# A change to a kernel

A Trainium2 kernel in raw Bass. Each change is traced through the code before it is run; then its result is given, and at the end why.

## The inputs

The reference program's inputs, by name, type and shape:

~~~text
x: float32 [32, 32, 128]
cond_1024: float32 [32, 128]
L0_cond_Wx: float32 [128, 128]
L0_cond_Wh: float32 [128, 128]
L0_cond_b: float32 [128]
L0_ffn_norm_scale: float32 [128]
L0_ffn_wg: float32 [128, 16]
L0_ffn_bg: float32 [16]
L0_ffn_w1: float32 [16, 128, 256]
L0_ffn_b1: float32 [16, 256]
L0_ffn_w2: float32 [16, 128, 128]
L0_ffn_b2: float32 [16, 128]
~~~

## The kernel

This version passes the check below.

~~~python
import concourse.bass as bass
from concourse import mybir
from contextlib import ExitStack
def adaln_rnn_moe_kernel(nc, wx_x, small, bg, w1, w2, b2, out):
    F32 = mybir.dt.float32
    F32R = mybir.dt.float32r
    U32 = mybir.dt.uint32
    ALU = mybir.AluOpType
    ACT = mybir.ActivationFunctionType
    AX = mybir.AxisListType
    H, E, _, I = w1.shape
    D = wx_x.shape[0]
    NTOK = wx_x.shape[1] - H
    N, T = 32, NTOK // 32
    P = 128
    W = 512
    K = 4
    LIMIT, EPS = 7.0, 1e-05
    TL = P // N
    NT = NTOK // P
    NG = 4
    EG = E // NG
    NP = E // 2
    CHUNKS = [2, 2, 4]
    NC = len(CHUNKS)
    TILE0 = [sum(CHUNKS[:c]) for c in range(NC + 1)]
    EXPERTS = [W // (n * P) for n in CHUNKS]
    UNIT0 = [sum(E // r for r in EXPERTS[:c]) for c in range(NC + 1)]
    NU = UNIT0[NC]
    GAP = 1
    WARM, WARM_START = 512, 6
    LAG = 6
    POOL_LAG = 3
    ACT_DEPTH, SUM_DEPTH = 8, 6
    GROUP0 = list(range(CHUNKS[0])) + list(range(CHUNKS[0], NT + 1, 2))
    W1_DVE, W1_LOW_DVE = 2, 3
    XW_AT = [0, 3, 0, 1, 2, 1, 2, 3]
    XW_GAP = {3: 5, 4: 3, 6: 4, 7: 6}
    NQ = NT // 2
    PW = 2 * P
    FIRST = UNIT0[NC - 1]
    SPLIT = list(range(FIRST, NU - 4))
    SPLIT_RUNS = [[u for u in SPLIT if u // 4 == k] for k in sorted({u // 4 for u in SPLIT})]
    W2_HIGH, W2_LOW = [13, 14, 17], [16, 17, 18]
    SPLIT_DEPTH = 3
    DVE_PRODUCT = list(range(FIRST + 4, NU, 2))
    STEP_SLOTS = 2
    W1_AT = TL + 1
    HEAD = TL * CHUNKS[0]
    STATS = [None] + [(TL * 2 * (q + 1) - 1 - HEAD) // STEP_SLOTS + 1 for q in range(1, NQ)]
    RSTD = [None] + [v + 1 for v in STATS[1:]]
    POWER = [None, STATS[1] - 1] + STATS[2:]
    GATES = [0] + [v + 2 for v in STATS[1:]]
    GATES_T = [v + 1 for v in GATES[:-1]] + [None]
    LAST_T = GATES[-1] + 2
    ADD_H = 3
    GATE_HALF = [2, 0, 1, 2]
    GATE_GROUPS = 4
    EQ = E // GATE_GROUPS
    GR = 5 * E
    LOW_AT = 32
    ctx = ExitStack()
    with ctx:
        def sb(name, shape, dt=F32):
            return ctx.enter_context(nc.sbuf_tensor(name, shape, dt))
        def pb(name):
            return ctx.enter_context(nc.psum_tensor(name, [P, W], F32))
        def sem(name):
            return ctx.enter_context(nc.semaphore(name))
        wx_x_sb = sb("wx_x_sb", [D, H + NT * P])
        wx_sb, xT = wx_x_sb[:, 0:H], wx_x_sb[:, H:H + NT * P]
        SM = small.shape[1]
        small_h = sb("small_h", [P, SM + T * N])
        wh_sb = small_h[:, 0:H]
        b_col = small_h[:, H:H + 2]
        b1_sb = small_h[:, H + 2:H + 2 + 2 * E]
        wg_sb = small_h[:, H + 2 + 2 * E:H + 2 + 3 * E]
        hT = small_h[:, SM - N:SM + T * N]
        bg_sb = sb("bg_sb", [P, E])
        b2_sb = sb("b2_sb", [GR, H])
        b2_w = sb("b2_w", [GR, H], F32R)
        w1_sb = sb("w1_sb", [H, E, 2, I])
        w2_sb = sb("w2_sb", [P, E, H])
        warm = nc.const_aps.tensor(1.0, [P, WARM], mybir.dt.bfloat16)
        ident = sb("ident", [P, P])
        zeros = sb("zeros", [P, P])
        ones = sb("ones", [P, 1])
        neg_half = sb("neg_half", [P, 1])
        euler = sb("euler", [P, 2, K - 1])
        limit_col = sb("limit_col", [P, 1])
        iota_e = sb("iota_e", [P, E])
        wg_scaled = sb("wg_scaled", [H, E])
        lim_b1a = sb("lim_b1a", [P, E])
        one_b1b = sb("one_b1b", [P, E])
        w1_hi = sb("w1_hi", [H, E, 2, P], F32R)
        w1_lo = sb("w1_lo", [H, E, 2, P], F32R)
        sq = sb("sq", [H, NT * P])
        xn = sb("xn", [H, NT * P])
        xn_hi = sb("xn_hi", [H, NT * P], F32R)
        xn_lo = sb("xn_lo", [H, NT * P], F32R)
        meansq = sb("meansq", [P, NT])
        rstd = sb("rstd", [P, NT])
        raw = sb("raw", [P, NT, E])
        logits = sb("logits", [P, NT, E])
        top = sb("top", [P, NT, 8])
        top_i = sb("top_i", [P, NT, 8], U32)
        top_f = sb("top_f", [P, NT, K])
        diff = sb("diff", [P, NT, K])
        expo = sb("expo", [P, NT, K])
        den = sb("den", [P, NT])
        inv = sb("inv", [P, NT])
        hot = sb("hot", [P, NT, E, K])
        gate_sum = sb("gate_sum", [P, NT, E])
        gates_w = sb("gates_w", [P, NT, 6 * E])
        gT = sb("gT", [E, NT * P])
        gS = sb("gS", [GR, NT * P], F32R)
        gate_rows = nc.dram_tensor("gate_rows", [NQ, E, PW], F32)
        gate_cols = sb("gate_cols", [P, 3, E, PW])
        lin = sb("lin", [P, 2, W])
        act = sb("act", [P, ACT_DEPTH, W])
        actg = sb("actg", [P, SUM_DEPTH, W])
        act_hi = sb("act_hi", [P, SPLIT_DEPTH, W], F32R)
        act_lo = sb("act_lo", [P, SPLIT_DEPTH, W], F32R)
        w2_hi = sb("w2_hi", [P, len(SPLIT), H], F32R)
        w2_lo = sb("w2_lo", [P, len(SPLIT), H], F32R)
        yT = sb("yT", [P, NT * P])
        psA = [pb("psA0"), pb("psA1")]
        psB = [pb("psB0"), pb("psB1")]
        psX, psY, psR, psM = pb("psX"), pb("psY"), pb("psR"), pb("psM")
        wx_x0_loaded = sem("wx_x0_loaded")
        small_loaded = sem("small_loaded")
        x1_loaded = sem("x1_loaded")
        x_loaded = sem("x_loaded")
        bg_loaded = sem("bg_loaded")
        b2_loaded = sem("b2_loaded")
        w1_loaded = [sem(f"w1_loaded{g}") for g in range(NG)]
        w2_loaded = [sem(f"w2_loaded{g}") for g in range(NG)]
        ident_ready = sem("ident_ready")
        consts_ready = sem("consts_ready")
        b1_ready = sem("b1_ready")
        wg_ready = sem("wg_ready")
        w1_ready = sem("w1_ready")
        w1_half_ready = sem("w1_half_ready")
        w1_hi_ready = sem("w1_hi_ready")
        m_mm = sem("m_mm")
        sum1_mm = sem("sum1_mm")
        raw_mm = sem("raw_mm")
        raw_read = sem("raw_read")
        m_read = sem("m_read")
        step_mm = sem("step_mm")
        step_done = sem("step_done")
        sq_ready = sem("sq_ready")
        mean_ready = sem("mean_ready")
        xh_ready = sem("xh_ready")
        rstd_ready = sem("rstd_ready")
        xn_hi_ready = sem("xn_hi_ready")
        xn_ready = sem("xn_ready")
        top_ready = sem("top_ready")
        index_ready = sem("index_ready")
        hot_ready = sem("hot_ready")
        inv_ready = sem("inv_ready")
        scale_done = sem("scale_done")
        rows_written = sem("rows_written")
        cols_loaded = [[sem(f"cols_loaded{q}_{k}") for k in range(GATE_GROUPS)] for q in range(NQ)]
        gates_mm = sem("gates_mm")
        gT_ready = sem("gT_ready")
        gS_ready = sem("gS_ready")
        b2_ready = sem("b2_ready")
        a_mm = sem("a_mm")
        b_mm = sem("b_mm")
        y_mm = sem("y_mm")
        y_done = sem("y_done")
        relu_done = sem("relu_done")
        swish_done = sem("swish_done")
        lin_done = sem("lin_done")
        act_done = sem("act_done")
        actg_done = sem("actg_done")
        actg_tail = sem("actg_tail")
        actg_dve = sem("actg_dve")
        act_hi_ready = sem("act_hi_ready")
        act_lo_ready = sem("act_lo_ready")
        w2_hi_ready = sem("w2_hi_ready")
        w2_lo_ready = sem("w2_lo_ready")
        yT_ready = sem("yT_ready")
        stored = sem("stored")
        dve_chain = sem("dve_chain")
        pool_chain = sem("pool_chain")
        block = ctx.enter_context(nc.Block())
        def cols(c):
            return slice(TILE0[c] * P, TILE0[c + 1] * P)
        def tiles(c):
            return slice(TILE0[c], TILE0[c + 1])
        def group_tiles(g):
            return range(GROUP0[g], GROUP0[g + 1])
        def group_cols(g, at=0):
            return slice(at + GROUP0[g] * P, at + GROUP0[g + 1] * P)
        def last_group(c):
            return GROUP0.index(TILE0[c + 1]) - 1
        def pair_tiles(q):
            return range(2 * q, 2 * q + 2)
        def pair_group(q):
            return GROUP0.index(2 * q + 2) - 1
        def first_pair(c):
            return TILE0[c] // 2
        def unit(u):
            c = max(k for k in range(NC) if UNIT0[k] <= u)
            return c, (u - UNIT0[c]) * EXPERTS[c], EXPERTS[c]
        def part(c, k):
            return slice(k * CHUNKS[c] * P, (k + 1) * CHUNKS[c] * P)
        def width(u):
            c, e0, r = unit(u)
            return r * CHUNKS[c] * P
        def pieces(u):
            h = W // 2
            return [slice(0, h), slice(h, W)] if u == NU - 1 else [slice(0, width(u))]
        def w2_run(i):
            run = SPLIT_RUNS[i]
            k = SPLIT.index(run[0])
            return slice(k, k + len(run)), slice(run[0] - FIRST, run[-1] + 1 - FIRST)
        def split_slot(u):
            return u + LAG - (1 if u < NU - LAG else 2)
        def wait_product(eng, u):
            if u in DVE_PRODUCT:
                eng.wait_ge(actg_dve, DVE_PRODUCT.index(u) + 1)
            else:
                eng.wait_ge(actg_done, u + 1 - len([b for b in DVE_PRODUCT if b < u]))
        def y_bank(c):
            return psY if c == 0 else psR
        def y_end(k):
            o = [slice(0, PW), slice(PW, W)][k]
            return o, (psM if k else psY)[:, 0:o.stop - o.start]
        def gate_block(u, o):
            c, e0, r = unit(u)
            k = GATE_HALF[first_pair(c)]
            if r > 1:
                return gate_cols[:, k, e0:e0 + r, :]
            return gate_cols[:, k + o.start // PW:k + o.stop // PW, e0, :]
        def by_pair(t):
            return t.rearrange("p (r n) -> p r n", n=PW)
        def gates_here(eng, u):
            c, e0, r = unit(u)
            for q in range(first_pair(c), first_pair(c + 1)):
                for k in range(e0 // EQ, (e0 + r - 1) // EQ + 1):
                    eng.wait_ge(cols_loaded[q][k], 16)
        def w1_low_count(p, a):
            return p + 1 if p < W1_LOW_DVE else 2 * (p - W1_LOW_DVE) + a + 1
        def steps_at(u, slot):
            t = HEAD + STEP_SLOTS * u + slot
            return [t] if slot < STEP_SLOTS and t < T else []
        def xw_cols(j, n):
            k = XW_AT[j]
            return (psX if j == 1 else psY if j in (0, 3, 4) else psR)[:, k * P:(k + n) * P]
        def step_psum(t):
            k = t % TL
            return xw_cols(t // TL, 1)[:, k * N:(k + 1) * N]
        def at(table, v):
            return [k for k, w in enumerate(table) if w is not None and w == v]
        def psM_turn(what):
            order = [("stats", 0), ("rstd", 0), ("rstd", 1)]
            later = []
            for q in range(1, NQ):
                g = pair_group(q)
                later += [(STATS[q], 1, ("stats", g)), (RSTD[q], 2, ("rstd", g))]
            order += [k[2] for k in sorted(later, key=lambda k: k[:2])]
            return order.index(what) + 1
        def store(eng, o, ps=slice(0, P)):
            eng.dma_start(out[ps, o], yT[ps, o]).then_inc(stored, 16)
        @block.sync
        def _(sp):
            sp.dma_start(wx_x_sb[:, 0:H + P], wx_x[:, 0:H + P]).then_inc(wx_x0_loaded, 16)
            sp.dma_start(wx_x_sb[:, H + P:H + 3 * P], wx_x[:, H + P:H + 3 * P]).then_inc(x1_loaded, 16)
            sp.dma_start(wx_x_sb[:, H + 3 * P:], wx_x[:, H + 3 * P:]).then_inc(x_loaded, 16)
            for g in range(NG):
                ge = slice(g * EG, (g + 1) * EG)
                sp.dma_start(w1_sb[:, ge, :, :], w1[:, ge, :, :]).then_inc(w1_loaded[g], 16)
                if g == 1:
                    sp.dma_start(bg_sb[:, :], bg.partition_broadcast(P)).then_inc(bg_loaded, 16)
            for g in range(NG):
                ge = slice(g * EG, (g + 1) * EG)
                sp.dma_start(w2_sb[:, ge, :], w2[:, ge, :]).then_inc(w2_loaded[g], 16)
            def spread_gates(q):
                qc = slice(q * PW, (q + 1) * PW)
                sp.wait_ge(gT_ready, q + 1)
                sp.dma_start(gate_rows[q, :, :], gT[:, qc]).then_inc(rows_written, 16)
                sp.wait_ge(rows_written, 16 * (q + 1))
                if GATE_HALF[q] in GATE_HALF[:q]:
                    sp.wait_ge(actg_done, UNIT0[1])
                for k in range(GATE_GROUPS):
                    es = slice(k * EQ, (k + 1) * EQ)
                    sp.dma_start(gate_cols[:, GATE_HALF[q], es, :],
                                 gate_rows[q, es, :].partition_broadcast(P)).then_inc(cols_loaded[q][k], 16)
            for q in range(NQ):
                spread_gates(q)
            for c in range(NC - 1):
                sp.wait_ge(yT_ready, c + 1)
                store(sp, cols(c))
            for k in range(2):
                o = slice((NT - 4 + 2 * k) * P, (NT - 2 + 2 * k) * P)
                sp.wait_ge(yT_ready, NC + k)
                store(sp, o, slice(0, P) if k == 0 else slice(0, P // 2))
            sp.wait_ge(stored, 16 * (NC + 2))
        @block.gpsimd
        def _(pool):
            chain = [0]
            def link(ins):
                chain[0] += 1
                ins.then_inc(pool_chain, 1)
                pool.wait_ge(pool_chain, chain[0])
            link(nc.gpsimd.memset(zeros[:, :], 0.0))
            nc.gpsimd.affine_select(out=ident[:, :], in_=zeros[:, :], compare_op=ALU.not_equal, fill=1.0, base=0,
                                    pattern=[[-1, P]], channel_multiplier=1).then_inc(ident_ready, 1)
            nc.gpsimd.memset(ones[:, :], 1.0)
            nc.gpsimd.memset(neg_half[:, :], -0.5)
            nc.gpsimd.memset(euler[:, :, :], 2.718281828459045)
            nc.gpsimd.memset(limit_col[:, :], LIMIT)
            nc.gpsimd.memset(expo[:, :, 0:1], 1.0)
            nc.gpsimd.memset(gates_w[:, :, :], 0.0)
            nc.gpsimd.iota(iota_e[:, :], pattern=[[1, E]], base=0, channel_multiplier=0,
                           allow_small_or_imprecise_dtypes=True).then_inc(consts_ready, 1)
            pool.wait_ge(consts_ready, 1)
            def power_rstd(g):
                ts = group_tiles(g)
                if g == 1:
                    pool.wait_ge(mean_ready, 1)
                else:
                    pool.wait_ge(m_read, psM_turn(("stats", g)))
                nc.gpsimd.tensor_tensor(rstd[:, ts.start:ts.stop], meansq[:, ts.start:ts.stop],
                                        neg_half[:, :].to_broadcast([P, len(ts)]), ALU.pow).then_inc(rstd_ready, 1)
            def power_expo(q):
                tq = slice(2 * q, 2 * q + 2)
                pool.wait_ge(top_ready, q + 1)
                chain[0] += 1
                nc.gpsimd.tensor_tensor(expo[:, tq, 1:K], euler[:, :, :], diff[:, tq, 1:K],
                                        ALU.pow).then_inc(pool_chain, 1)
            def place_expo(q):
                pool.wait_ge(pool_chain, chain[0])
                pool.wait_ge(index_ready, q + 1)
                tq = slice(2 * q, 2 * q + 2)
                nc.gpsimd.tensor_tensor(hot[:, tq, :, :], hot[:, tq, :, :],
                                        expo[:, tq, :].rearrange("p j (o k) -> p j o k", o=1)
                                        .to_broadcast([P, 2, E, K]), ALU.mult).then_inc(hot_ready, 1)
            def xn_low(g):
                pool.wait_ge(xn_hi_ready, g + 1)
                pool.wait_ge(m_read, psM_turn(("rstd", g)))
                nc.gpsimd.tensor_tensor(xn_lo[:, group_cols(g)], xn[:, group_cols(g)],
                                        xn_hi[:, group_cols(g)].bitcast(F32), ALU.subtract).then_inc(xn_ready, 1)
            def w1_low(p, a):
                pool.wait_ge(w1_hi_ready, 2 * (p - W1_DVE) + a + 1)
                pe_ = slice(2 * p, 2 * p + 2)
                nc.gpsimd.tensor_tensor(w1_lo[:, pe_, a, :], w1_sb[:, pe_, a, :], w1_hi[:, pe_, a, :].bitcast(F32),
                                        ALU.subtract).then_inc(w1_half_ready, 1)
            def add_residuals(q):
                qc = slice(q * PW, (q + 1) * PW)
                pool.wait_ge(step_done, 2 * TL * (q + 1))
                pool.wait_ge(x_loaded if q else x1_loaded, 16)
                nc.gpsimd.tensor_tensor(xT[:, qc], xT[:, qc], hT[:, N + q * PW:N + (q + 1) * PW],
                                        ALU.add).then_inc(xh_ready, 1)
            def gate_product(u):
                pool.wait_ge(act_done, u + 1)
                gates_here(pool, u)
                if u >= SUM_DEPTH:
                    pool.wait_ge(y_mm, u - SUM_DEPTH + 1)
                w = slice(0, width(u))
                nc.gpsimd.tensor_tensor(by_pair(actg[:, u % SUM_DEPTH, w]), by_pair(act[:, u % ACT_DEPTH, w]),
                                        gate_block(u, w), ALU.mult).then_inc(actg_done, 1)
            def act_low(u):
                i = SPLIT.index(u)
                pool.wait_ge(act_hi_ready, i + 1)
                if i >= SPLIT_DEPTH:
                    pool.wait_ge(y_mm, SPLIT[i - SPLIT_DEPTH] + 1)
                nc.gpsimd.tensor_tensor(act_lo[:, i % SPLIT_DEPTH, :], actg[:, u % SUM_DEPTH, :],
                                        act_hi[:, i % SPLIT_DEPTH, :].bitcast(F32), ALU.subtract).then_inc(act_lo_ready, 1)
            def w2_low(i):
                to, es = w2_run(i)
                pool.wait_ge(w2_hi_ready, i + 1)
                nc.gpsimd.tensor_tensor(w2_lo[:, to, :], w2_sb[:, es, :], w2_hi[:, to, :].bitcast(F32),
                                        ALU.subtract).then_inc(w2_lo_ready, 1)
            power_rstd(0)
            power_rstd(1)
            power_expo(0)
            place_expo(0)
            for p in range(W1_LOW_DVE, NP):
                for a in range(2):
                    w1_low(p, a)
            for v in range(NU - 1 + POOL_LAG):
                for q in at(RSTD, v - 1):
                    xn_low(pair_group(q))
                for q in at(POWER, v):
                    power_rstd(pair_group(q))
                for q in at(RSTD, v):
                    power_expo(q)
                    place_expo(q)
                for i in at(W2_LOW, v):
                    w2_low(i)
                if v >= POOL_LAG and v - POOL_LAG not in DVE_PRODUCT:
                    gate_product(v - POOL_LAG)
                for u in SPLIT:
                    if split_slot(u) == v:
                        act_low(u)
                for q in at(GATES, v - 1):
                    add_residuals(q)
        @block.scalar
        def _(acte):
            acte.dma_start(small_h[:, 0:SM], small).then_inc(small_loaded, 16)
            acte.dma_start(b2_sb[:, :], b2).then_inc(b2_loaded, 16)
            acte.wait_ge(ident_ready, 1)
            nc.scalar.activation(act[:, 0, 0:1], zeros[:, 0:1], ACT.Gelu_apprx_sigmoid)
            def tanh(t):
                acte.wait_ge(step_mm, t + 1)
                nc.scalar.activation(hT[:, (t + 1) * N:(t + 2) * N], step_psum(t), ACT.Tanh,
                                     bias=b_col[:, 0:1]).then_inc(step_done, 1)
            def w1_high(k):
                p, a = k // 2, k % 2
                pe_ = slice(2 * p, 2 * p + 2)
                acte.wait_ge(w1_loaded[2 * p // EG], 16)
                nc.scalar.activation(w1_hi[:, pe_, a, :], w1_sb[:, pe_, a, :], ACT.Copy).then_inc(w1_hi_ready, 1)
            def square(g):
                acte.wait_ge(step_done, TL * GROUP0[g + 1])
                nc.scalar.activation(sq[:, group_cols(g)], hT[:, group_cols(g, N)], ACT.Square).then_inc(sq_ready, 1)
            def scale_gates(q):
                acte.wait_ge(inv_ready, q + 1)
                for j in pair_tiles(q):
                    last = nc.scalar.activation(
                        gates_w[:, j, :].rearrange("p (a b e) -> p a b e", a=3, b=2)[:, :, 0, :],
                        gate_sum[:, j, :].rearrange("p (a e) -> p a e", a=1).to_broadcast([P, 3, E]),
                        ACT.Copy, scale=inv[:, j:j + 1])
                last.then_inc(scale_done, 1)
            def copy_gates(q):
                acte.wait_ge(gates_mm, q + 1)
                qc = slice(q * PW, (q + 1) * PW)
                nc.scalar.activation(gT[:, qc], psX[0:E, 0:PW], ACT.Copy).then_inc(gT_ready, 1)
            def act_high(u):
                i = SPLIT.index(u)
                wait_product(acte, u)
                if i >= SPLIT_DEPTH:
                    acte.wait_ge(y_mm, SPLIT[i - SPLIT_DEPTH] + 1)
                nc.scalar.activation(act_hi[:, i % SPLIT_DEPTH, :], actg[:, u % SUM_DEPTH, :],
                                     ACT.Copy).then_inc(act_hi_ready, 1)
            def w2_high(i):
                to, es = w2_run(i)
                for g in range(NG):
                    acte.wait_ge(w2_loaded[g], 16)
                nc.scalar.activation(w2_hi[:, to, :], w2_sb[:, es, :], ACT.Copy).then_inc(w2_hi_ready, 1)
            acte.wait_ge(small_loaded, 16)
            for t in range(HEAD):
                tanh(t)
                if t == TL:
                    square(0)
                elif t == HEAD - 1:
                    square(1)
                elif t >= W1_AT:
                    w1_high(2 * W1_DVE + t - W1_AT)
            acte.wait_ge(consts_ready, 1)
            for k in range(2 * W1_DVE + HEAD - 1 - W1_AT, 2 * NP):
                w1_high(k)
            for u in range(NU):
                c, e0, r = unit(u)
                for k in SPLIT:
                    if split_slot(k) == u:
                        act_high(k)
                if u == 0:
                    acte.wait_ge(b1_ready, 1)
                acte.wait_ge(a_mm, u + 1)
                for k in range(r):
                    if k == 1 and u < LAG:
                        for t in steps_at(u, 0):
                            tanh(t)
                    o = part(c, k)
                    last = nc.scalar.activation(psA[u % 2][:, o], psA[u % 2][:, o], ACT.Relu, scale=-1.0,
                                                bias=lim_b1a[:, e0 + k:e0 + k + 1])
                last.then_inc(relu_done, 1)
                if u >= LAG:
                    for t in steps_at(u, 0):
                        tanh(t)
                for q in range(1, NQ):
                    if GATES[q] + 1 == u:
                        scale_gates(q)
                acte.wait_ge(relu_done, u + 1)
                w = width(u)
                nc.scalar.activation(psA[u % 2][:, 0:w], psA[u % 2][:, 0:w], ACT.Gelu_apprx_sigmoid, scale=-1.0,
                                     bias=limit_col[:, :]).then_inc(swish_done, 1)
                for t in steps_at(u, 1):
                    tanh(t)
                if u == GATES[0]:
                    scale_gates(0)
                for q in at(GATES_T, u):
                    copy_gates(q)
                if u == LAST_T:
                    copy_gates(NQ - 1)
                for q in at(STATS, u + 1):
                    square(pair_group(q))
                for i in at(W2_HIGH, u):
                    w2_high(i)
            acte.wait_ge(yT_ready, NC + 1)
            store(acte, slice((NT - 2) * P, NT * P), slice(P // 2, P))
        @block.vector
        def _(dve):
            chain = [0]
            def link(ins):
                chain[0] += 1
                ins.then_inc(dve_chain, 1)
                dve.wait_ge(dve_chain, chain[0])
            def stats(g):
                ts = group_tiles(g)
                n = len(ts)
                if g == 1:
                    dve.wait_ge(sum1_mm, 1)
                else:
                    dve.wait_ge(m_mm, psM_turn(("stats", g)))
                mean = nc.vector.tensor_scalar(meansq[:, ts.start:ts.stop], (psX if g == 1 else psM)[:, 0:n], 1.0 / H, EPS,
                                               ALU.mult, ALU.add)
                if g < CHUNKS[0]:
                    mean.then_inc(mean_ready if g else m_read, 1)
                else:
                    copy_raw(ts, psM).then_inc(m_read, 1)
            def copy_raw(ts, bank):
                return nc.vector.tensor_copy(raw[:, ts.start:ts.stop, :], bank[:, 16:16 + len(ts) * E]
                                             .rearrange("p (j e) -> p j e", e=E))
            def normalise(g):
                m = psM_turn(("rstd", g))
                dve.wait_ge(m_mm, m)
                h, n = hT[:, group_cols(g, N)], psM[:, 0:len(group_tiles(g)) * P]
                nc.vector.scalar_tensor_tensor(xn_hi[:, group_cols(g)], h, b_col[:, 1:2], n, ALU.mult,
                                               ALU.mult).then_inc(xn_hi_ready, 1)
                nc.vector.scalar_tensor_tensor(xn[:, group_cols(g)], h, b_col[:, 1:2], n, ALU.mult,
                                               ALU.mult).then_inc(m_read, 1)
                if g >= CHUNKS[0]:
                    return
                dve.wait_ge(m_read, m)
                dve.wait_ge(xn_hi_ready, g + 1)
                nc.vector.tensor_tensor(xn_lo[:, group_cols(g)], xn[:, group_cols(g)],
                                        xn_hi[:, group_cols(g)].bitcast(F32), ALU.subtract).then_inc(xn_ready, 1)
            def mark(ins):
                chain[0] += 1
                ins.then_inc(dve_chain, 1)
            def settled():
                dve.wait_ge(dve_chain, chain[0])
            def route_logits(q):
                dve.wait_ge(rstd_ready, pair_group(q) + 1)
                for j in pair_tiles(q):
                    last = nc.vector.scalar_tensor_tensor(logits[:, j, :], raw[:, j, :], rstd[:, j:j + 1], bg_sb[:, :],
                                                          ALU.mult, ALU.add)
                mark(last)
            def route_top(q):
                settled()
                for j in pair_tiles(q):
                    last = nc.vector.max(top[:, j, :], logits[:, j, :])
                mark(last)
            def route_index(q):
                settled()
                ts = slice(2 * q, 2 * q + 2)
                nc.vector.tensor_tensor(diff[:, ts, :], top[:, ts, 0:K], top[:, ts, 0:1].to_broadcast([P, 2, K]),
                                        ALU.subtract).then_inc(top_ready, 1)
                for j in pair_tiles(q):
                    last = nc.vector.max_index(top_i[:, j, :], top[:, j, :], logits[:, j, :])
                mark(last)
            def route_float(q):
                settled()
                mark(nc.vector.tensor_copy(top_f[:, 2 * q:2 * q + 2, :], top_i[:, 2 * q:2 * q + 2, 0:K]))
            def route_hot(q):
                settled()
                ts = slice(2 * q, 2 * q + 2)
                nc.vector.tensor_tensor(
                    hot[:, ts, :, :],
                    iota_e[:, :].rearrange("p (a e o) -> p a e o", a=1, o=1).to_broadcast([P, 2, E, K]),
                    top_f[:, ts, :].rearrange("p j (o k) -> p j o k", o=1).to_broadcast([P, 2, E, K]),
                    ALU.is_equal).then_inc(index_ready, 1)
            def gates_sum(q):
                dve.wait_ge(hot_ready, q + 1)
                ts = slice(2 * q, 2 * q + 2)
                nc.vector.tensor_reduce(gate_sum[:, ts, :], hot[:, ts, :, :], AX.X, ALU.add)
                mark(nc.vector.tensor_reduce(den[:, ts], expo[:, ts, :], AX.X, ALU.add))
            def gates_inverse(q):
                settled()
                nc.vector.reciprocal(inv[:, 2 * q:2 * q + 2], den[:, 2 * q:2 * q + 2]).then_inc(inv_ready, 1)
            def gates_halves(q):
                dve.wait_ge(gT_ready, q + 1)
                low, qc = slice(LOW_AT, LOW_AT + E), slice(q * PW, (q + 1) * PW)
                mark(nc.vector.tensor_copy(gS[:, qc], psX[0:GR, 0:PW]))
                settled()
                nc.vector.tensor_tensor(gS[low, qc], psX[low, 0:PW], gS[low, qc].bitcast(F32),
                                        ALU.subtract).then_inc(gS_ready, 1)
            def close_gates(q):
                gates_sum(q)
                gates_inverse(q)
            def b2_parts():
                dve.wait_ge(b2_loaded, 16)
                mark(nc.vector.tensor_copy(b2_w[:, :], b2_sb[:, :]))
                settled()
                low = slice(GR - E, GR)
                nc.vector.tensor_tensor(b2_w[low, :], b2_sb[low, :], b2_w[low, :].bitcast(F32),
                                        ALU.subtract).then_inc(b2_ready, 1)
            def w1_halves(p):
                pe_ = slice(2 * p, 2 * p + 2)
                if p < W1_DVE:
                    dve.wait_ge(w1_loaded[2 * p // EG], 16)
                    mark(nc.vector.tensor_copy(w1_hi[:, pe_, :, :], w1_sb[:, pe_, :, :]))
                    settled()
                else:
                    dve.wait_ge(w1_hi_ready, 2 * (p - W1_DVE) + 2)
                nc.vector.tensor_tensor(w1_lo[:, pe_, :, :], w1_sb[:, pe_, :, :], w1_hi[:, pe_, :, :].bitcast(F32),
                                        ALU.subtract).then_inc(w1_ready, 1)
            def add_h(c):
                dve.wait_ge(y_mm, UNIT0[c + 1])
                dve.wait_ge(xh_ready, first_pair(c + 1))
                nc.vector.tensor_tensor(yT[:, cols(c)], xT[:, cols(c)], y_bank(c)[:, 0:CHUNKS[c] * P],
                                        ALU.add).then_inc(yT_ready, 1)
            dve.wait_ge(small_loaded, 16)
            nc.vector.tensor_scalar(wg_scaled[:, :], wg_sb, b_col[:, 1:2], None, ALU.mult).then_inc(wg_ready, 1)
            nc.vector.tensor_scalar(lim_b1a[:, :], b1_sb[:, 0:E], -1.0, LIMIT, ALU.mult, ALU.add)
            nc.vector.tensor_scalar(one_b1b[:, :], b1_sb[:, E:2 * E], 1.0, None, ALU.add).then_inc(b1_ready, 1)
            b2_parts()
            w1_halves(0)
            stats(0)
            w1_halves(1)
            normalise(0)
            stats(1)
            dve.wait_ge(raw_mm, 1)
            copy_raw(pair_tiles(0), psB[0]).then_inc(raw_read, 1)
            dve.wait_ge(consts_ready, 1)
            dve.wait_ge(bg_loaded, 16)
            dve.wait_ge(raw_read, 1)
            route_logits(0)
            normalise(1)
            route_top(0)
            route_index(0)
            route_float(0)
            route_hot(0)
            w1_halves(W1_DVE)
            for v in range(NU):
                for c in range(NC - 1):
                    if v == UNIT0[c + 1] + LAG + (ADD_H if c == 0 else 0):
                        add_h(c)
                for q in at(RSTD, v - 1):
                    normalise(pair_group(q))
                if v < NU:
                    c, e0, r = unit(v)
                    dve.wait_ge(b_mm, v + 1)
                    for k in range(r):
                        o = part(c, k)
                        last = nc.vector.tensor_scalar(lin[:, v % 2, o], psB[v % 2][:, o],
                                                       one_b1b[:, e0 + k:e0 + k + 1], LIMIT + 1.0, ALU.add, ALU.min)
                    last.then_inc(lin_done, 1)
                for q in at(STATS, v):
                    stats(pair_group(q))
                for q in at(GATES, v):
                    close_gates(q)
                if v < NU:
                    dve.wait_ge(lin_done, v + 1)
                    dve.wait_ge(swish_done, v + 1)
                    w = width(v)
                    if v in DVE_PRODUCT:
                        to = psX[:, 0:w]
                    else:
                        to = act[:, v % ACT_DEPTH, 0:w]
                        if v >= ACT_DEPTH and v - ACT_DEPTH not in DVE_PRODUCT:
                            wait_product(dve, v - ACT_DEPTH)
                    nc.vector.scalar_tensor_tensor(to, lin[:, v % 2, 0:w], 1.0 - LIMIT,
                                                   psA[v % 2][:, 0:w], ALU.max, ALU.mult).then_inc(act_done, 1)
                    if v in DVE_PRODUCT:
                        dve.wait_ge(act_done, v + 1)
                        gates_here(dve, v)
                        dve.wait_ge(y_mm, v - SUM_DEPTH + 1)
                        nc.vector.tensor_tensor(by_pair(actg[:, v % SUM_DEPTH, 0:w]), by_pair(psX[:, 0:w]),
                                                gate_block(v, slice(0, w)), ALU.mult).then_inc(actg_dve, 1)
                for q in at(GATES_T, v - 1):
                    gates_halves(q)
                if v == LAST_T + 1:
                    gates_halves(NQ - 1)
                for q in at(RSTD, v):
                    route_logits(q)
                    route_top(q)
                    route_index(q)
                    route_float(q)
                    route_hot(q)
            u = NU - 1
            dve.wait_ge(act_done, NU)
            gates_here(dve, u)
            dve.wait_ge(y_mm, u - SUM_DEPTH + 1)
            for o in pieces(u):
                nc.vector.tensor_tensor(by_pair(actg[:, u % SUM_DEPTH, o]), by_pair(act[:, u % ACT_DEPTH, o]), gate_block(u, o),
                                        ALU.mult).then_inc(actg_tail, 1)
            dve.wait_ge(xh_ready, NQ)
            for k in range(2):
                dve.wait_ge(y_done, k + 1)
                o, y = y_end(k)
                o = slice((NT - 4) * P + o.start, (NT - 4) * P + o.stop)
                nc.vector.tensor_tensor(yT[:, o], xT[:, o], y, ALU.add).then_inc(yT_ready, 1)
        @block.tensor
        def _(pe):
            def turn(what):
                if psM_turn(what) > 1:
                    pe.wait_ge(m_read, psM_turn(what) - 1)
            def x_wx(j, n, start=True):
                pe.wait_ge(x_loaded if j > 2 else x1_loaded if j else wx_x0_loaded, 16)
                nc.tensor.matmul(xw_cols(j, n), wx_sb, xT[:, j * P:(j + n) * P], start=start, stop=True,
                                 skip_group_check=True)
            def step(t):
                if t:
                    pe.wait_ge(step_done, t)
                nc.tensor.matmul(step_psum(t), wh_sb, hT[:, t * N:(t + 1) * N], start=False, stop=True,
                                 skip_group_check=True).then_inc(step_mm, 1)
            def sums(g):
                pe.wait_ge(sq_ready, g + 1)
                if g != 1:
                    turn(("stats", g))
                bank = psX if g == 1 else psM
                for k, j in enumerate(group_tiles(g)):
                    last = nc.tensor.matmul(bank[:, k:k + 1], sq[:, j * P:(j + 1) * P], ones[:, :], start=True, stop=True)
                return last
            def raw_logits(ts, bank):
                for j in ts:
                    k = j % 2
                    last = nc.tensor.matmul(bank[:, 16 + k * E:16 + (k + 1) * E], hT[:, N + j * P:N + (j + 1) * P],
                                            wg_scaled[:, :], start=True, stop=True)
                return last
            def lay_rstd(g):
                pe.wait_ge(rstd_ready, g + 1)
                turn(("rstd", g))
                for k, j in enumerate(group_tiles(g)):
                    last = nc.tensor.transpose(psM[:, k * P:(k + 1) * P], rstd[:, j:j + 1].to_broadcast([P, P]),
                                               ident[:, :])
                last.then_inc(m_mm, 1)
            def keep_warm(n, w=WARM):
                for _ in range(n):
                    nc.tensor.matmul(psA[1][:, 0:w], warm[:, 0:P], warm[:, 0:w], start=True, stop=True)
            def transpose_gates(q):
                pe.wait_ge(scale_done, q + 1)
                if q:
                    pe.wait_ge(gS_ready, q)
                for k, j in enumerate(pair_tiles(q)):
                    last = nc.tensor.transpose(psX[0:GR, k * P:(k + 1) * P], gates_w[:, j, 0:GR], ident[:, :])
                last.then_inc(gates_mm, 1)
            def up(u, a, bank, done):
                c, e0, r = unit(u)
                passes = ((w1_hi, xn_hi), (w1_lo, xn_hi), (w1_hi, xn_lo))
                order = [(k, m) for k in range(r) for m in range(3)]
                first, end = [(k, 0) for k in range(r)], [(k, 2) for k in range(r)]
                if u == 0 and a == 0:
                    order = sorted(order, key=lambda km: km[1] == 2)
                    first, end = order[:1], order[-1:]
                for k, m in order:
                    if m == 2 and k == 0 and a == 0 and u == UNIT0[c]:
                        pe.wait_ge(xn_ready, last_group(c) + 1)
                    w, x_part = passes[m]
                    last = nc.tensor.matmul(bank[:, part(c, k)], w[:, e0 + k, a, :], x_part[:, cols(c)],
                                            start=((k, m) in first), stop=((k, m) in end))
                last.then_inc(done, 1)
            def y_parts(c):
                if c < NC - 1:
                    return [(slice(0, CHUNKS[c] * P), y_bank(c)[:, 0:CHUNKS[c] * P])]
                return [y_end(k) for k in range(2)]
            def down(u):
                c, e0, r = unit(u)
                n = CHUNKS[c] * P
                if u == UNIT0[c]:
                    if c == 0:
                        pe.wait_ge(b2_ready, 1)
                    elif c == 1:
                        pe.wait_ge(step_done, T)
                    else:
                        pe.wait_ge(yT_ready, 1)
                        pe.wait_ge(m_read, psM_turn(("rstd", pair_group(NQ - 1))))
                    pe.wait_ge(gS_ready, first_pair(c + 1))
                    for o, y in y_parts(c):
                        nc.tensor.matmul(y, b2_w[:, :], gS[:, cols(c)][:, o], start=True, stop=False)
                if u in SPLIT:
                    i = SPLIT.index(u)
                    pe.wait_ge(w2_lo_ready, [u in run for run in SPLIT_RUNS].index(True) + 1)
                    passes = ((w2_hi, act_hi), (w2_lo, act_hi), (w2_hi, act_lo))
                    for m, (w, x_part) in enumerate(passes):
                        if m == 2:
                            pe.wait_ge(act_lo_ready, i + 1)
                        else:
                            pe.wait_ge(act_hi_ready, i + 1)
                        for o, y in y_parts(c):
                            last = nc.tensor.matmul(y, w[:, i, :], x_part[:, i % SPLIT_DEPTH, o], start=False, stop=False)
                    last.then_inc(y_mm, 1)
                    return
                wait_product(pe, u)
                if c == 0:
                    pe.wait_ge(w2_loaded[(e0 + r - 1) // EG], 16)
                for k in range(r):
                    for o, y in y_parts(c):
                        a = part(c, k) if r > 1 else o
                        last = nc.tensor.matmul(y, w2_sb[:, e0 + k, :], actg[:, u % SUM_DEPTH, a],
                                                start=False, stop=(e0 + k == E - 1))
                last.then_inc(y_mm, 1)
            def down_half(u, k):
                c, e0, r = unit(u)
                o, y = y_end(k)
                if u < NU - 1:
                    wait_product(pe, u)
                else:
                    pe.wait_ge(actg_tail, 2)
                ins = nc.tensor.matmul(y, w2_sb[:, e0, :], actg[:, u % SUM_DEPTH, o],
                                       start=False, stop=(u == NU - 1))
                if u == NU - 1:
                    ins.then_inc(y_done, 1)
            keep_warm(WARM_START)
            x_wx(0, 1)
            pe.wait_ge(small_loaded, 16)
            for t in range(HEAD):
                step(t)
                if t == TL + 1:
                    pe.wait_ge(consts_ready, 1)
                    sums(0).then_inc(m_mm, 1)
                elif t == HEAD - 1:
                    lay_rstd(0)
                if t in XW_GAP:
                    x_wx(XW_GAP[t], 1, start=False)
                if t in (0, 1):
                    x_wx(t + 1, 1)
                keep_warm(GAP)
                if t == HEAD - 1:
                    keep_warm(GAP)
            sums(1).then_inc(sum1_mm, 1)
            pe.wait_ge(wg_ready, 1)
            raw_logits(range(0, 2), psB[0]).then_inc(raw_mm, 1)
            x_wx(7, 1, start=False)
            keep_warm(GAP)
            lay_rstd(1)
            keep_warm(2 * GAP)
            for v in range(NU):
                c, e0, r = unit(v)
                if c == 0:
                    pe.wait_ge(w1_ready if v < W1_LOW_DVE else w1_half_ready, w1_low_count(v, 0))
                if v == UNIT0[c]:
                    pe.wait_ge(xn_hi_ready, last_group(c) + 1)
                if v >= 2:
                    pe.wait_ge(act_done, v - 1)
                up(v, 0, psA[v % 2], a_mm)
                if v < LAG:
                    for t in steps_at(v, 0):
                        step(t)
                if v >= 2:
                    pe.wait_ge(lin_done, v - 1)
                if v == 0:
                    pe.wait_ge(raw_read, 1)
                if W1_LOW_DVE <= v < UNIT0[1]:
                    pe.wait_ge(w1_half_ready, w1_low_count(v, 1))
                up(v, 1, psB[v % 2], b_mm)
                if v >= LAG:
                    for t in steps_at(v, 0):
                        step(t)
                if v < LAG:
                    for q in at(GATES_T, v):
                        transpose_gates(q)
                for q in at(STATS, v):
                    sums(pair_group(q))
                    raw_logits(pair_tiles(q), psM).then_inc(m_mm, 1)
                if v == LAST_T:
                    transpose_gates(NQ - 1)
                if v >= LAG:
                    down(v - LAG)
                    for q in at(GATES_T, v):
                        transpose_gates(q)
                for t in steps_at(v, 1):
                    step(t)
                for q in at(RSTD, v):
                    lay_rstd(pair_group(q))
            rest = range(SPLIT[-1] + 1, NU)
            for u in range(NU - LAG, rest.start):
                down(u)
            for u in rest:
                down_half(u, 0)
            for u in rest:
                down_half(u, 1)
def kernel(**inputs):
    import numpy as _np
    import concourse.bacc as _bacc
    from concourse import mybir as _mybir
    from concourse.bass_utils import run_bass_kernel_spmd as _run
    nc = _bacc.Bacc("TRN2", target_bir_lowering=False, num_devices=1)
    f = {k.split("_", 1)[1] if k.startswith("L0_") else k: _np.asarray(v) for k, v in inputs.items()}
    N, T, D = f["x"].shape
    w1 = f["ffn_w1"].reshape(f["ffn_w1"].shape[:2] + (-1, 2))
    b1 = f["ffn_b1"]
    laid = {
        "wx_x": _np.concatenate([f["cond_Wx"], f["x"].transpose(2, 1, 0).reshape(D, T * N)], axis=1),
        "small": _np.concatenate([f["cond_Wh"], f["cond_b"][:, None], f["ffn_norm_scale"][:, None], b1[:, 0::2].T,
                                  b1[:, 1::2].T, f["ffn_wg"], f["cond_1024"].T], axis=1),
        "bg": f["ffn_bg"],
        "w1": w1.transpose(1, 0, 3, 2),
        "w2": f["ffn_w2"].transpose(1, 0, 2),
        "b2": _np.tile(f["ffn_b2"], (5, 1)),
    }
    arrays, args = {}, []
    for name, a in laid.items():
        a = _np.ascontiguousarray(a)
        arrays[f"in_{name}"] = a
        args.append(nc.dram_tensor(f"in_{name}", a.shape, _mybir.dt.from_np(a.dtype), kind="ExternalInput").ap())
    out = nc.dram_tensor("out", (D, T * N), _mybir.dt.float32, kind="ExternalOutput").ap()
    adaln_rnn_moe_kernel(nc, *args, out)
    r = _run(nc, [arrays], core_ids=[0])
    return _np.ascontiguousarray(r.results[0]["out"].reshape(D, T, N).transpose(2, 1, 0))
~~~

## The check

Each version is built for the chip and then run in the instruction-level simulator with its race detector on. The run must end, and the outputs must be finite and agree with the reference within bounds. A version can fail by a data race, a semaphore race, a deadlock, NaN or inf, wrong values, a read of memory that it has not written, or a refusal by the build. The simulator fills memory that was never written with NaN and refuses most reads of bytes that still belong to an earlier tile.

## Change 1, to the kernel above

~~~diff
--- before.py
+++ after.py
@@ -42,6 +42,11 @@
     SPLIT = list(range(FIRST, NU - 4))
     SPLIT_RUNS = [[u for u in SPLIT if u // 4 == k] for k in sorted({u // 4 for u in SPLIT})]
     W2_HIGH, W2_LOW = [13, 14, 17], [16, 17, 18]
+    TAIL_FIRST = SPLIT[-1] + 1
+    TAIL = [TAIL_FIRST, TAIL_FIRST + 2, TAIL_FIRST + 1]
+    TAIL_TO = slice(len(SPLIT), len(SPLIT) + len(TAIL))
+    TAIL_FROM = slice(TAIL_FIRST - FIRST, NU - 1 - FIRST)
+    W2_TAIL_HIGH, W2_TAIL_LOW = 18, 19
     SPLIT_DEPTH = 3
     DVE_PRODUCT = list(range(FIRST + 4, NU, 2))
     STEP_SLOTS = 2
@@ -121,9 +126,11 @@
         actg = sb("actg", [P, SUM_DEPTH, W])
         act_hi = sb("act_hi", [P, SPLIT_DEPTH, W], F32R)
         act_lo = sb("act_lo", [P, SPLIT_DEPTH, W], F32R)
-        w2_hi = sb("w2_hi", [P, len(SPLIT), H], F32R)
-        w2_lo = sb("w2_lo", [P, len(SPLIT), H], F32R)
-        yT = sb("yT", [P, NT * P])
+        w2_hi = sb("w2_hi", [P, len(SPLIT) + len(TAIL), H], F32R)
+        w2_lo = sb("w2_lo", [P, len(SPLIT) + len(TAIL), H], F32R)
+        tail_hi = w1_lo[:, 0:len(TAIL), :, :].rearrange("p e a f -> p e (a f)")
+        tail_lo = w1_lo[:, len(TAIL):2 * len(TAIL), :, :].rearrange("p e a f -> p e (a f)")
+        yT = sq
         psA = [pb("psA0"), pb("psA1")]
         psB = [pb("psB0"), pb("psB1")]
         psX, psY, psR, psM = pb("psX"), pb("psY"), pb("psR"), pb("psM")
@@ -181,6 +188,11 @@
         act_lo_ready = sem("act_lo_ready")
         w2_hi_ready = sem("w2_hi_ready")
         w2_lo_ready = sem("w2_lo_ready")
+        w2_tail_ready = sem("w2_tail_ready")
+        w2_tail_hi = sem("w2_tail_hi")
+        tail_hi_ready = sem("tail_hi_ready")
+        tail_lo_ready = sem("tail_lo_ready")
+        tail_last_ready = sem("tail_last_ready")
         yT_ready = sem("yT_ready")
         stored = sem("stored")
         dve_chain = sem("dve_chain")
@@ -399,6 +411,10 @@
                         act_low(u)
                 for q in at(GATES, v - 1):
                     add_residuals(q)
+            for i in range(len(TAIL) - 1):
+                pool.wait_ge(tail_hi_ready, i + 1)
+                nc.gpsimd.tensor_tensor(tail_lo[:, i, :], actg[:, TAIL[i] % SUM_DEPTH, PW:W],
+                                        tail_hi[:, i, :].bitcast(F32), ALU.subtract).then_inc(tail_lo_ready, 1)
         @block.scalar
         def _(acte):
             acte.dma_start(small_h[:, 0:SM], small).then_inc(small_loaded, 16)
@@ -429,6 +445,10 @@
                 acte.wait_ge(gates_mm, q + 1)
                 qc = slice(q * PW, (q + 1) * PW)
                 nc.scalar.activation(gT[:, qc], psX[0:E, 0:PW], ACT.Copy).then_inc(gT_ready, 1)
+            def tail_high(u):
+                wait_product(acte, u)
+                nc.scalar.activation(tail_hi[:, TAIL.index(u), :], actg[:, u % SUM_DEPTH, PW:W],
+                                     ACT.Copy).then_inc(tail_hi_ready, 1)
             def act_high(u):
                 i = SPLIT.index(u)
                 wait_product(acte, u)
@@ -491,6 +511,11 @@
                     square(pair_group(q))
                 for i in at(W2_HIGH, u):
                     w2_high(i)
+                if u == W2_TAIL_HIGH:
+                    nc.scalar.activation(w2_hi[:, TAIL_TO, :], w2_sb[:, TAIL_FROM, :], ACT.Copy).then_inc(w2_tail_hi, 1)
+            acte.wait_ge(b_mm, FIRST + 2 * len(TAIL))
+            for u in TAIL:
+                tail_high(u)
             acte.wait_ge(yT_ready, NC + 1)
             store(acte, slice((NT - 2) * P, NT * P), slice(P // 2, P))
         @block.vector
@@ -667,6 +692,10 @@
                     gates_halves(q)
                 if v == LAST_T + 1:
                     gates_halves(NQ - 1)
+                if v == W2_TAIL_LOW:
+                    dve.wait_ge(w2_tail_hi, 1)
+                    nc.vector.tensor_tensor(w2_lo[:, TAIL_TO, :], w2_sb[:, TAIL_FROM, :], w2_hi[:, TAIL_TO, :].bitcast(F32),
+                                            ALU.subtract).then_inc(w2_tail_ready, 1)
                 for q in at(RSTD, v):
                     route_logits(q)
                     route_top(q)
@@ -680,6 +709,10 @@
             for o in pieces(u):
                 nc.vector.tensor_tensor(by_pair(actg[:, u % SUM_DEPTH, o]), by_pair(act[:, u % ACT_DEPTH, o]), gate_block(u, o),
                                         ALU.mult).then_inc(actg_tail, 1)
+            i = len(TAIL) - 1
+            dve.wait_ge(tail_hi_ready, i + 1)
+            nc.vector.tensor_tensor(tail_lo[:, i, :], actg[:, TAIL[i] % SUM_DEPTH, PW:W],
+                                    tail_hi[:, i, :].bitcast(F32), ALU.subtract).then_inc(tail_last_ready, 1)
             dve.wait_ge(xh_ready, NQ)
             for k in range(2):
                 dve.wait_ge(y_done, k + 1)
@@ -797,6 +830,19 @@
                                        start=False, stop=(u == NU - 1))
                 if u == NU - 1:
                     ins.then_inc(y_done, 1)
+            def down_tail():
+                o, y = y_end(1)
+                pe.wait_ge(w2_tail_ready, 1)
+                for m, (w, x_part) in enumerate(((w2_hi, tail_hi), (w2_lo, tail_hi), (w2_hi, tail_lo))):
+                    for i in range(len(TAIL)):
+                        if m == 0:
+                            pe.wait_ge(tail_hi_ready, i + 1)
+                        elif m == 2 and i < len(TAIL) - 1:
+                            pe.wait_ge(tail_lo_ready, i + 1)
+                        elif m == 2:
+                            pe.wait_ge(tail_last_ready, 1)
+                        k = len(SPLIT) + TAIL[i] - TAIL_FIRST
+                        nc.tensor.matmul(y, w[:, k, :], x_part[:, i, :], start=False, stop=False)
             keep_warm(WARM_START)
             x_wx(0, 1)
             pe.wait_ge(small_loaded, 16)
@@ -862,10 +908,10 @@
             rest = range(SPLIT[-1] + 1, NU)
             for u in range(NU - LAG, rest.start):
                 down(u)
-            for u in rest:
+            for u in TAIL + [NU - 1]:
                 down_half(u, 0)
-            for u in rest:
-                down_half(u, 1)
+            down_tail()
+            down_half(NU - 1, 1)
 def kernel(**inputs):
     import numpy as _np
     import concourse.bacc as _bacc
~~~

### Trace

1. The hunks in order.
   - Constants: `TAIL`, `TAIL_TO`, `TAIL_FROM`, `W2_TAIL_HIGH, W2_TAIL_LOW`.
   - Buffers: `w2_hi`/`w2_lo` gain `len(TAIL)` rows; `tail_hi`/`tail_lo` are views of `w1_lo`; `yT = sq`.
   - Five new semaphores.
   - Pool: two `tail_lo` subtractions after its loop.
   - ACT: `tail_high`, a copy into `w2_hi[:, TAIL_TO, :]` at u = 18, a wait on `b_mm`, three tail copies.
   - DVE: `w2_lo[:, TAIL_TO, :]` at v = 19, and a last `tail_lo` row after the pieces.
   - PE: `down_tail` into `y_end(1)`, and a new order of the closing loops.

2. Numbers. `LOW_AT = 32` matches the second high copy at 2E, so E = 16. The psum slices over all partitions give H = 128. `CHUNKS = [2, 2, 4]` gives `EXPERTS = [2, 2, 1]`, `UNIT0 = [0, 8, 16, 32]`, NU = 32, FIRST = 16. `SPLIT` is 16..27 (12 units). `TAIL = [28, 30, 29]`, `TAIL_TO` = 12:15, `TAIL_FROM` = 12:15. `DVE_PRODUCT = [20, 22, 24, 26, 28, 30]`. Space: two tensors grow by 3·128·4 B each, 3072 B, and yT's 4096 B go, so the total shrinks.

3. Are the views legal? `w1_lo` is [128, 16, 2, 128] F32R. `w1_lo[:, 0:3, :, :]` merged over (a f) gives [128, 3, 256], contiguous within a row. `tail_lo` takes experts 3..5. The source `actg[:, slot, PW:W]` has 256 columns, so shapes agree. Every operand starts at partition 0 in SBUF, so Pool touches no PSUM and the DVE subtractions have both inputs in one quadrant.

4. Can a tail write hit weights still needed? `up` reads `w1_lo` at expert e0 + k; in the last chunk e0 = u − 16, so experts 0..5 are last read by units 16..21. ACT has `acte.wait_ge(b_mm, FIRST + 2 * len(TAIL))`, that is 22, and `up(21, 1, ...)` makes the 22nd increment, after `up(21, 0)`. The Trainium skill states that matmuls start and complete in program order, so all earlier reads have ended. Units 22..31 read experts 6..15, outside both views. Pool and DVE write `tail_lo` only after `tail_hi_ready`, which ACT raises past that wait. The original writers of experts 0..5 are `w1_halves` for p = 0..2, which PE awaited through `w1_ready`. This aliasing holds.

5. Does `yT = sq` collide? sq is written by `square` on ACT and read only by `sums`. `add_h(0)` runs at v = 17 on columns 0:256, which belong to groups 0 and 1. DVE passed `m_mm` in `stats(0)` and `sum1_mm` in `stats(1)` long before. `add_h(1)` at v = 22 overwrites group 2. Its `stats` at v = 4 waited on the `m_mm` increment of `raw_logits`, issued after `sums`, and PE completes in order. Groups 3 and 4 (STATS 8 and 12) are closed likewise before the final adds. The last `square` is at u = 11, so ACT does not write sq after any yT write. Both tensors are [128, 1024] F32.

6. Extra w2 rows. At u = 18 ACT reads `w2_sb[:, 12:15]`; it waited on all four `w2_loaded` in `w2_high(0)` at u = 13, so the data is loaded. DVE waits for `w2_tail_hi` at v = 19. It has already passed `swish_done` 20, which ACT issues later than that copy, so no stall cycle arises there. PE waits for `w2_tail_ready`, which covers the hi rows through DVE. Rows 12..14 have no other writer.

7. Who makes the tail activations? `tail_high(28)`: `actg_dve` ≥ 5. `tail_high(30)`: ≥ 6. `tail_high(29)`: `actg_done` ≥ 30 − 5 = 25, with excluded products 20, 22, 24, 26, 28. Slots are 28→4, 30→0, 29→5, 31→1; a reuse would need unit 34 or later, so nothing overwrites them. Pool reads slots 4 and 0, written by DVE, after `tail_hi_ready` 1 and 2, which follow ACT's waits on `actg_dve`. DVE reads slot 5, written by Pool, after `tail_hi_ready` 3, which follows ACT's wait on `actg_done`. All these reads are ordered.

8. Could the end deadlock? DVE issues the `actg` product of 28 and 30 inside its loop and both `actg_tail` increments before waiting on `tail_hi_ready` 3. ACT leaves its loop after unit 31, then needs products 28, 30, 29. Product 29 on Pool, at v = 32, needs `act_done` 30 and `y_mm` 24; the latter comes from `down(23)` at PE v = 29. Pool's preceding `act_low(27)` needs `act_high(27)` in ACT's u = 31, which waits for `y_mm` 25, from `down(24)` at v = 30. DVE's unit 31 needs `y_mm` 26, from `down(25)` at v = 31, before PE leaves its loop. None of these depends on `down_half` or `down_tail`. PE then needs `actg_tail` 2, tail hi, lo and last, all of which come without PE. ACT's wait for `yT_ready` 4 stands after all three tail copies. No cycle remains.

9. Semaphores: `tail_hi_ready` has only ACT as incrementer, in queue order. `tail_lo_ready` counts two Pool increments; DVE's row has its own `tail_last_ready`. `w2_tail_hi` and `w2_tail_ready` have one increment each. No threshold can be met by another engine's increment.

10. Is the sum right? `y_end(1)` is `psM[:, 0:256]` for columns 256:512. `down(16)` opened both halves with the bias matmul, `start=True`; everything after accumulates. `down_tail` uses k = 12 + TAIL[i] − 28, so rows 12, 14, 13 pair with tail rows 0, 1, 2 for units 28, 30, 29, experts 12, 14, 13. The passes are hi·hi, lo·hi, hi·lo, omitting only the tiny lo·lo, as in `down`. `down_half(31, 1)` adds unit 31 with `stop=True` and raises `y_done` to 2. The first half receives 28, 30, 29, 31 once each into psY, raising `y_done` to 1. Both operands of each `down_tail` matmul are F32R.

11. Bank conflict: after `y_done` 1, DVE reads psY while PE writes psM, different banks. psM is read by DVE only after `y_done` 2. This is clean.

12. Weighing. No fault was found. The riskiest new access is ACT's write of `tail_hi` over `w1_lo` experts 0..2 while PE may still run `up`; ACT's `a_mm` wait at u = 31 already covers every read through unit 21, expert 5, and `acte.wait_ge(b_mm, FIRST + 2 * len(TAIL))` covers them once more. The forecast is that the version passes.

Verdict before the run: it passes the check (chance of passing: 93 in 100).

### Result

The version passed the check. It also gave the right result on a Trainium2 chip.

## Why change 1 passed

A near version was refused by the build:

~~~text
AssertionError: ran out of SBUF while allocating tensor yT (dt.float32[128, 1024]); need 4096B, have 1600B (base=227744, top=229344)
  line 940, in kernel: adaln_rnn_moe_kernel(nc, *args, out)
  line 133, in adaln_rnn_moe_kernel: yT = sb("yT", [P, NT * P])
  line 70, in sb: return ctx.enter_context(nc.sbuf_tensor(name, shape, dt))
~~~

From that version to this one:

~~~diff
--- before.py
+++ after.py
@@ -131,5 +131,5 @@
         tail_hi = w1_lo[:, 0:len(TAIL), :, :].rearrange("p e a f -> p e (a f)")
         tail_lo = w1_lo[:, len(TAIL):2 * len(TAIL), :, :].rearrange("p e a f -> p e (a f)")
-        yT = sb("yT", [P, NT * P])
+        yT = sq
         psA = [pb("psA0"), pb("psA1")]
         psB = [pb("psB0"), pb("psB1")]
~~~

The tightest place is SBUF space. `w2_hi` and `w2_lo` each gain `len(TAIL)` = 3 rows of 128 four-byte values, 1536 B each, 3072 B per partition in all. `yT = sq` pays for that.

The near version differs only in `yT = sb("yT", [P, NT * P])`. Its message gives base 227744 and top 229344: 1600 B free against 4096 B, short by 2496 B. Recounted from that base, the passing kernel reached 224672 before `yT` and 228768 after it, 576 B under the top. The new version ends at 227744. The limit comes from the message, the sizes from the code.

The alias is safe because `sq` is dead by then. The last `square` is issued at u = 11. `add_h(0)` writes at v = 17 and `add_h(1)` at v = 22, after DVE passed the `m_mm` and `sum1_mm` waits in `stats`. The Trainium skill's page on TensorE states that matmuls complete in program order, so the `sums` reads have ended.

The other alias, `tail_hi` and `tail_lo` over experts 0 to 5 of `w1_lo`, is kept right by ACT's waits on PE: `acte.wait_ge(a_mm, u + 1)` at u = 31 already covers the end of unit 21, the last reader, and `acte.wait_ge(b_mm, FIRST + 2 * len(TAIL))`, which is 22, covers it once more.

The trace in hindsight. The forecast was right. Step 2 decided the space: "the total shrinks", by 4096 − 3072 = 1024 B. Step 5 closed the reuse of `sq`, and step 4 the reuse of `w1_lo`. Step 12 ranked the `w1_lo` alias as riskiest; the near run instead shows the space that `yT = sq` frees, which step 2 had counted. The recounted values agree: `b_mm` 22, `actg_done` 25, slots 4, 0, 5 and 1, rows 12, 14 and 13, and `y_mm` 24, 25 and 26. The result settles the doubts about deadlock, races and the sum in the simulator; the chip run separately gave the right result. Removing the `b_mm` wait: not run.

To carry over. When a change enlarges SBUF tensors in a nearly full kernel and pays by aliasing an old buffer, add up the bytes gained and freed, then find the last reader and writer of the old contents and the wait that puts each before the first new write.
